# A change to a kernel

A Trainium2 kernel in Tile for eight cores. Each change is traced through the code before it is run; then its result is given, and at the end why.

## The inputs

From the reference program:

~~~python
kernel_name = 'mk_vit_tower_cls_d1_tok_img1024_r4_911b40'
~~~

The reference program's inputs, by name, type and shape, before any split over the cores:

~~~text
x: bfloat16 [32, 3, 256, 256]
cls_tok: bfloat16 [1, 1, 256]
L0_tok_scharr: bfloat16 [2, 1, 3, 3]
L0_attn_W1: bfloat16 [256, 1024]
L0_attn_b1: bfloat16 [1024]
L0_attn_W2: bfloat16 [256, 256]
L0_attn_b2: bfloat16 [256]
L0_attn_gamma: bfloat16 [256]
L0_attn_beta: bfloat16 [256]
L0_ffn_r1_w: bfloat16 [128, 262]
L0_ffn_r1_b: bfloat16 [128]
L0_ffn_r2_w: bfloat16 [32, 128]
L0_ffn_w_up: bfloat16 [32, 1024, 256]
L0_ffn_w_down: bfloat16 [32, 256, 512]
L0_ffn_a_up: bfloat16 [16, 256, 256]
L0_ffn_a_down: bfloat16 [16, 256, 128]
~~~

## The kernel

This version passes the check below. Parts that the changes do not touch are left out, as marked.

~~~python
import contextlib
from concourse import mybir
import concourse.bass as bass
from concourse.libnrt import PhysicalAddress, get_dma_mask_from_physical, logical_to_physical_core_id
F32 = mybir.dt.float32
F16 = mybir.dt.float16
BF = mybir.dt.bfloat16
I32 = mybir.dt.int32
A = mybir.ActivationFunctionType
O = mybir.AluOpType
X = mybir.AxisListType.X
SHARD = ("core_a", "core_b", "hbm")
ALL = [list(range(8))]
S = 257
CAP = 321
STEPS = (256, 32, 4, 1, 512, 64, 8, 1)
def input_shard_spec():
    return {
        "x": (SHARD, None, None, None),
        "L0_ffn_w_up": (SHARD, None, None),
        "L0_ffn_w_down": (SHARD, None, None),
        "L0_ffn_a_up": (SHARD, None, None),
        "L0_ffn_a_down": (SHARD, None, None),
    }
def kernel(tc, ins, outs):
    nc = tc.nc
    out = outs[0]
    V, P_, AC, T = nc.vector, nc.gpsimd, nc.scalar, nc.tensor
    pid = nc.sync.partition_id()
    xall = nc.dram_tensor("xall", [8, 9, 128, 256], F16)
    yall = nc.dram_tensor("yall", [4, 3, 8, 107, 256], BF)
    with (
        tc.tile_pool(name="c", bufs=1) as C,
        tc.tile_pool(name="big", bufs=1) as B,
        contextlib.ExitStack() as ES,
        contextlib.ExitStack() as ES2,
    ):
        B0 = B
        W = ES.enter_context(tc.tile_pool(name="wf", bufs=2))
        FA = ES.enter_context(tc.tile_pool(name="fa", bufs=1))
        scharr = ins["L0_tok_scharr"]
        kraw = C.tile([128, 18], BF, name="kraw")
        nc.sync.dma_start(out=kraw[:], in_=scharr[:].rearrange("a b c d -> (a b c d)").partition_broadcast(128))
        xt = {}
        def load_x(b):
            xt[b] = FA.tile([128, 3, 2, 256], BF, name="xt", bufs=3)
            nc.sync.dma_start(out=xt[b][:], in_=ins["x"][b].rearrange("c (t p) w -> p c t w", p=128))
        load_x(0)
        HT = FA.tile([128, 256], F16, name="HT")
        HW = FA.tile([128, 4, 2, 2, 32], F16, name="HW")
        b1v = C.tile([128, 256], BF, name="b1v")
        V.memset(b1v[:], 0.0)
        onesr = C.tile([128, 128], BF, name="onesr")
        ones = C.tile([128, 256], F32, name="ones")
        V.memset(ones[:], 1.0)
        xh = FA.tile([24, 3, 256], BF, name="xh")
# ... lines 57 to 63 left out
        w1 = C.tile([128, 2, 1024], BF, name="w1")
        nc.sync.dma_start(out=w1[:], in_=ins["L0_attn_W1"][:].rearrange("(a p) n -> p a n", p=128))
        vraw = C.tile([13, 128], BF, name="vraw")
# ... lines 67 to 70 left out
        clsb = C.tile([128, 256], BF, name="clsb")
# ... lines 72 to 75 left out
        w2b = C.tile([128, 2, 256], BF, name="w2b")
        nc.sync.dma_start(out=w2b[:], in_=ins["L0_attn_W2"][:].rearrange("(a p) n -> p a n", p=128))
        b2b = C.tile([128, 256], BF, name="b2b")
        nc.sync.dma_start(out=b2b[:], in_=ins["L0_attn_b2"][:].partition_broadcast(128))
        r1b = C.tile([128, 262], BF, name="r1b")
        nc.sync.dma_start(out=r1b[:], in_=ins["L0_ffn_r1_w"][:])
        r2b = C.tile([32, 128], BF, name="r2b")
        nc.sync.dma_start(out=r2b[:], in_=ins["L0_ffn_r2_w"][:])
        wuT = B.tile([128, 4, 2, 1024], BF, name="wuT")
        auT = B.tile([128, 2, 2, 256], BF, name="auT")
        wdT = B.tile([128, 4, 4, 256], BF, name="wdT")
        adT = B.tile([128, 2, 1, 256], BF, name="adT")
# ... lines 88 to 93 left out
        id32 = C.tile([128, 128], F32, name="id32")
# ... lines 95 to 98 left out
        sdn = C.tile([128, 128], F32, name="sdn")
        P_.affine_select(out=sdn[:], in_=ones[:, :128], pattern=[[1, 128]], compare_op=O.is_equal, fill=0.0, base=1, channel_multiplier=-1)
        sup = C.tile([128, 128], F32, name="sup")
        P_.affine_select(out=sup[:], in_=ones[:, :128], pattern=[[1, 128]], compare_op=O.is_equal, fill=0.0, base=-1, channel_multiplier=-1)
        P_.memset(HW[:], 0.0)
        kb = C.tile([128, 2, 3, 3], F32, name="kb")
        V.tensor_scalar(out=kb[:].rearrange("p a b c -> p (a b c)"), in0=kraw[:], scalar1=0.5, scalar2=None, op0=O.mult)
        bm = id32[:24, 0:24].rearrange("p (a h b) -> p a h b", a=3, h=2)
        for h, (ky, col) in enumerate(((0, 0), (2, 31))):
            hw3 = FA.tile([24, 4, 2, 3], F32, name=f"hw3{h}")
            P_.tensor_tensor(out=hw3[:], in0=bm[:, :, h, :].rearrange("p a b -> p b a").unsqueeze(2).to_broadcast([24, 4, 2, 3]), in1=kb[:24, :, ky, :].unsqueeze(1).to_broadcast([24, 4, 2, 3]), op=O.mult)
            hw1 = FA.tile([24, 4, 2], F32, name=f"hw1{h}")
# ... lines 111 to 113 left out
        hg_ = FA.tile([24, 256], F32, name="hg_")
        band = C.tile([128, 2, 3, 128], F16, name="band")
        bu = FA.tile([128, 2, 3, 128], F16, name="bu")
        bd = FA.tile([128, 2, 3, 128], F16, name="bd")
        gh = FA.tile([128, 4, 2, 258], F16, name="gh")
        gl = FA.tile([128, 4, 2, 258], F16, name="gl")
# ... lines 120 to 122 left out
        wz = FA.tile([128, 512], BF, name="wz")
# ... lines 124 to 131 left out
        def gray(b):
            g = W.tile([128, 2, 256], F32, name="g")
# ... lines 134 to 162 left out
        halfn = C.tile([128, 16], F32, name="halfn")
        P_.memset(halfn[:], -0.5)
        epsc = C.tile([128, 2, 2], F32, name="epsc")
        P_.memset(epsc[:, 0], 1e-5)
        P_.memset(epsc[:, 1], 0.0)
        expc = C.tile([128, 2, 2], F32, name="expc")
        P_.memset(expc[:, 0], -0.5)
        P_.memset(expc[:, 1], 0.5)
        vcb = C.tile([128, 256], F16, name="vcb")
        P_.memset(vcb[:], 0.0)
        scp = [C.tile([128, 256], F16, name=f"scp{i}") for i in range(2)]
        for t in scp:
            P_.memset(t[:], 0.0)
        rid = C.tile([128, 8, 4, 9], F32, name="rid")
        P_.memset(rid[:], 0.0)
        tiny = C.tile([128, 1], F32, name="tiny")
        P_.memset(tiny[:], 1e-6)
        vp = [C.tile([128, 2, 512], F16, name=f"vp{i}") for i in range(2)]
        for t in vp:
            P_.memset(t[:], 0.0)
        h2 = B.tile([128, 9, 256], F32, name="h2")
        xfb = B.tile([128, 9, 256], F16, name="xfb")
        P_.memset(xfb[:, 8, :], 0.0)
        P_.memset(h2[:, 8, :], 0.0)
        zc = C.tile([128, 2, 4], F16, name="zc")
        zc2 = C.tile([128, 2, 4], BF, name="zc2")
        with (
            tc.tile_pool(name="pg", bufs=2, space=bass.MemoryType.PSUM) as PG,
            tc.tile_pool(name="py", bufs=1, space=bass.MemoryType.PSUM) as PY,
            tc.tile_pool(name="psc", bufs=2, space=bass.MemoryType.PSUM) as PS,
            tc.tile_pool(name="pav", bufs=1, space=bass.MemoryType.PSUM) as PA,
        ):
            def pg(shape, dt=F32):
                return PG.tile(shape, dt, name="g")
            def py(shape, dt=F32):
                return PY.tile(shape, dt, name="y")
            def psx(shape, dt=F32):
                n = 1
                for d in shape[1:]:
                    n *= d
                t = PS.tile([128, 1024 if dt == F32 else 2048], dt, name="sp")
                f = t[:shape[0], :n]
                if len(shape) == 2:
                    return f
                if len(shape) == 3:
                    return f.rearrange("p (a b) -> p a b", a=shape[1])
                return f.rearrange("p (a b c) -> p a b c", a=shape[1], b=shape[2])
            def ln_stats(src, mv):
                st = W.tile([128, 6], F32, name="st")
                V.bn_stats(out=st[:], in_=src)
                V.bn_aggr(out=mv, in_=st[:])
            def rsq(dst, src, n, eps, np_=128):
                ve = W.tile([128, 4], F32, name="ve")
                V.tensor_scalar(out=ve[:np_, :n], in0=src, scalar1=eps, scalar2=None, op0=O.add)
                P_.tensor_tensor(out=dst, in0=ve[:np_, :n], in1=halfn[:np_, :n], op=O.pow)
            K = {}
            st_ = {}
            qm0 = []
            def front(b):
# ... lines 222 to 227 left out
                mv = W.tile([128, 2, 2], F32, name="mv1")
                for op in range(2):
                    j = b * 2 + op
                    pe_ = pg([128, 2, 256])
                    for oc in range(2):
                        n = 0
                        for gt in (gh, gl):
                            for kx in range(3):
                                T.matmul(pe_[:, oc, :], band[:, oc, kx, :], gt[:, b, op, kx:kx + 256], start=(n == 0 and oc == 0), stop=False, skip_group_check=True)
                                n += 1
                        if oc == 0:
                            yield
                    for oc in range(2):
                        cvi = T.matmul(pe_[96 * (1 - op):96 * (1 - op) + 32, oc, :], HW[:, b, 1 - op, oc, :], HT[:], start=False, stop=True, skip_group_check=True)
                    if b == 0 and op:
                        with tc.issue_after(cvi.ins):
                            wq = PS.tile([128, 1024], F32, name="sp")
                            for _ in range(10):
                                T.matmul(wq[:, :512], wz[:, :128], wz[:], start=True, stop=True, skip_group_check=True)
                    ab = W.tile([128, 2, 256], F32, name="ab")
                    AC.activation(out=ab[:], in_=pe_[:], func=A.Abs)
# ... lines 249 to 251 left out
                r1 = W.tile([128, 2], F32, name="r1")
# ... lines 253 to 255 left out
                for op in range(2):
                    xn = W.tile([128, 256], F16, name="xn")
# ... lines 258 to 260 left out
                xnT = W.tile([128, 2, 256], F16, name="xnT")
                V.tensor_copy(out=xnT[:], in_=px[:])
                fm = {}
                def proj(nm, base):
                    pp = pg([128, 2, 256])
                    d = W.tile([128, 2, 256], F16, name=nm + "T")
                    for t in range(2):
                        for a in range(2):
                            T.matmul(pp[:, t, :], w1[:, a, (base + t) * 128:(base + t + 1) * 128], xnT[:, a, :], start=(a == 0), stop=(a == 1))
                    for t in range(2):
                        AC.activation(out=d[:, t, :], in_=pp[:, t, :], func=A.Silu, bias=cols[:, base + t:base + t + 1])
                    fm[nm] = d
                yield
                proj("q", 4)
                qm = []
                for e in range(8):
                    t = W.tile([128, 2, 256], F16, name=f"qm{e}")
                    qi_ = V.tensor_scalar(out=t[:], in0=fm["q"][:], scalar1=pe[:, e:e + 1], scalar2=None, op0=O.mult)
                    if not qm0:
                        qm0.append(qi_)
                    qm.append(t)
                yield
                proj("k", 6)
                yield
                vpb = vp[b % 2]
                pp = pg([128, 2, 256])
                for kt in range(2):
                    for a in range(2):
                        T.matmul(pp[:, kt, :], xnT[:, a, kt * 128:(kt + 1) * 128], w1[:, a, 256:512], start=(a == 0), stop=False)
                    T.matmul(pp[:, kt, :], onesr[:], b1v[:], start=False, stop=True)
                for kt in range(2):
                    vw = bass.AP(vpb[:].tensor, vpb[:, kt, 0:1].offset, [list(vpb[:].ap[0]), [64, 8], [48, 2], [1, 16]])
                    AC.activation(out=vw, in_=pp[:, kt, :].rearrange("p (a e d) -> p a e d", a=8, e=2), func=A.Silu)
                yield
                proj("u", 0)
                if b:
                    for op in range(2):
                        P_.tensor_tensor(out=h2[:, b * 2 + op, :], in0=h2[:, b * 2 + op, :], in1=K["bW"][:], op=O.add)
                st_[b] = [fm, qm, vpb, None]
                yield
                ps_ = pg([16, 256])
                for a in range(2):
                    T.matmul(ps_[:], K["kcb"][:, a, :], fm["q"][:, a, :], start=(a == 0), stop=(a == 1))
                sc16 = scp[b % 2]
                AC.activation(out=sc16[:16], in_=ps_[:], func=A.Silu)
                st_[b][3] = sc16
                pq = pg([128, 2, 16])
                for kt in range(2):
                    for a in range(2):
                        T.matmul(pq[:, kt, :], fm["k"][:, a, kt * 128:(kt + 1) * 128], K["qcb"][:, a, :], start=(a == 0), stop=(a == 1))
                ac = W.tile([128, 2, 16], F16, name="ac")
                AC.activation(out=ac[:], in_=pq[:], func=A.Silu)
                yield
                pav = pg([16, 256])
                for kt in range(2):
                    vr_ = bass.AP(vpb[:].tensor, vpb[:, kt, 0:1].offset, [list(vpb[:].ap[0]), [64, 8], [48, 2], [1, 16]])
                    T.matmul(pav[:], ac[:, kt, :], vr_, start=(kt == 0), stop=(kt == 1))
                mav = W.tile([16, 256], F32, name="mav")
                V.tensor_tensor(out=mav[:], in0=pav[:], in1=mkr[:], op=O.mult)
                yield
                pz = pg([128, 2])
                for ht in range(2):
                    T.matmul(pz[:, ht:ht + 1], mav[:, ht * 128:(ht + 1) * 128], ones[:16, 0:1], start=True, stop=True, skip_group_check=True)
                avc = W.tile([128, 2], F32, name="avc")
                V.tensor_tensor(out=avc[:], in0=pz[:], in1=K["avcc"][:], op=O.add)
                V.tensor_tensor(out=zc[:, :, b], in0=avc[:], in1=K["pc"][:, 0:2], op=O.mult)
                yield
            wp = PS.tile([128, 1024], F32, name="sp")
            for _ in range(16):
                T.matmul(wp[:, :512], wz[:, :128], wz[:], start=True, stop=True, skip_group_check=True)
            frs = [front(b) for b in range(4)]
            id16 = C.tile([128, 128], F16, name="id16")
            V.tensor_copy(out=id16[:], in_=id32[:])
            idb = C.tile([128, 128], BF, name="idb")
# ... lines 335 to 337 left out
            v32 = C.tile([13, 128], F32, name="v32")
# ... lines 339 to 341 left out
            cols = C.tile([128, 13], F32, name="cols")
            V.tensor_copy(out=cols[:], in_=pt[:, :13])
            V.tensor_copy(out=h2[:, 8, :], in_=clsb[:])
            cmv = C.tile([128, 2], F32, name="cmv")
            ln_stats(h2[:, 8, :], cmv[:])
            crs = C.tile([128, 1], F32, name="crs")
            rsq(crs[:], cmv[:, 1:2], 1, 1e-5)
            xnc = C.tile([128, 256], F16, name="xnc")
# ... lines 350 to 352 left out
            mk = C.tile([128, 2, 16], F32, name="mk")
            o216 = ones[:, :32].rearrange("p (a b) -> p a b", a=2)
            P_.affine_select(out=mk[:], in_=o216, pattern=[[128, 2], [-16, 16]], compare_op=O.is_ge, fill=0.0, base=0, channel_multiplier=1)
            P_.affine_select(out=mk[:], in_=mk[:], pattern=[[-128, 2], [16, 16]], compare_op=O.is_ge, fill=0.0, base=15, channel_multiplier=-1)
            mkr = C.tile([16, 256], F32, name="mkr")
            P_.affine_select(out=mkr[:], in_=ones[:16, :], pattern=[[1, 256]], compare_op=O.is_ge, fill=0.0, base=0, channel_multiplier=-16)
            P_.affine_select(out=mkr[:], in_=mkr[:], pattern=[[-1, 256]], compare_op=O.is_ge, fill=0.0, base=15, channel_multiplier=16)
            pe = mk[:, 0, 0:8]
# ... lines 361 to 366 left out
            def prep():
                w2f = W.tile([128, 2, 256], F32, name="w2f", bufs=1)
                V.tensor_copy(out=w2f[:], in_=w2b[:])
                gw = W.tile([128, 2, 256], F32, name="gw", bufs=1)
                for a in range(2):
                    V.tensor_scalar(out=gw[:, a, :], in0=w2f[:, a, :], scalar1=cols[:, 8 + a:9 + a], scalar2=None, op0=O.mult)
                m256 = C.tile([128, 128], F32, name="m256")
# ... lines 374 to 377 left out
                Wy = C.tile([128, 2, 256], F16, name="Wy")
                for a in range(2):
                    V.tensor_tensor(out=Wy[:, a, :], in0=gw[:, a, :], in1=pt[:], op=O.subtract)
                cin16 = C.tile([128, 1], F16, name="cin16")
                P_.memset(cin16[:], 1.0 / 256)
                cinv = C.tile([128, 1], BF, name="cinv")
                P_.memset(cinv[:], 1.0 / 256)
                btr = W.tile([128, 2, 128], F32, name="btr", bufs=1)
# ... lines 386 to 390 left out
                bW = C.tile([128, 256], F32, name="bW")
# ... lines 392 to 395 left out
                r1s = W.tile([128, 2, 5], BF, name="r1s", bufs=1)
# ... lines 397 to 403 left out
                r1T = C.tile([128, 2, 128], F16, name="r1T")
                V.tensor_copy(out=r1T[:], in_=pt[:, :2, :])
                r1sT = C.tile([10, 128], BF, name="r1sT")
                V.tensor_copy(out=r1sT[:], in_=pt[:10, 2, :])
                r2f = W.tile([32, 128], F32, name="r2f")
# ... lines 409 to 411 left out
                r2T = C.tile([128, 32], F32, name="r2T")
# ... lines 413 to 420 left out
                def i2f(shape, pattern, base, cm, nm, np_=128):
                    ti = W.tile(shape, I32, name="it_" + nm, bufs=1)
                    P_.iota(ti[:np_], pattern=pattern, base=base, channel_multiplier=cm)
                    tf = C.tile(shape, F32, name=nm)
                    V.tensor_copy(out=tf[:np_], in_=ti[:np_])
                    return tf
                k7 = i2f([128, 7], [[1, 7]], 1, 0, "k7")
                iof = i2f([128, CAP], [[1, CAP]], 0, 0, "iof")
                io16 = C.tile([128, CAP], F16, name="io16")
                V.tensor_copy(out=io16[:], in_=iof[:])
                pidx = i2f([128, 1], [[0, 1]], 0, 1, "pidx")
                ge = W.tile([128, 3], F32, name="ge", bufs=1)
                for n, c in enumerate((32, 64, 96)):
                    V.tensor_scalar(out=ge[:, n:n + 1], in0=pidx[:], scalar1=float(c), scalar2=None, op0=O.is_ge)
                eb = C.tile([128, 1], F32, name="eb")
                V.tensor_reduce(out=eb[:], in_=ge[:], axis=X, op=O.add)
                ip = C.tile([128, 1], F32, name="ip")
                V.scalar_tensor_tensor(out=ip[:], in0=eb[:], scalar=-32.0, in1=pidx[:], op0=O.mult, op1=O.add)
                e321 = C.tile([128, 1], F32, name="e321")
                V.tensor_scalar(out=e321[:], in0=eb[:], scalar1=float(8 * CAP), scalar2=None, op0=O.mult)
                g8 = W.tile([128, 3], F32, name="g8", bufs=1)
                for n, c in enumerate((8, 16, 24)):
                    V.tensor_scalar(out=g8[:, n:n + 1], in0=ip[:], scalar1=float(c), scalar2=None, op0=O.is_ge)
                i8 = W.tile([128, 1], F32, name="i8", bufs=1)
                V.tensor_reduce(out=i8[:], in_=g8[:], axis=X, op=O.add)
                blk = C.tile([128, 128], F32, name="blk")
# ... lines 447 to 449 left out
                blk16 = C.tile([128, 128], F16, name="blk16")
                V.tensor_copy(out=blk16[:], in_=blk[:])
                sg7 = C.tile([128, 7], F32, name="sg7")
                P_.memset(sg7[:, 0:5], 1.0)
                P_.memset(sg7[:, 5:7], -1.0)
                need = C.tile([128, 7], F32, name="need")
                P_.memset(need[:, 0:5], float(CAP))
                P_.memset(need[:, 5:7], float(2 * CAP - 32 * 260))
                ks7 = W.tile([128, 7], F32, name="ks7", bufs=1)
                V.tensor_tensor(out=ks7[:], in0=k7[:], in1=sg7[:], op=O.mult)
                half7 = W.tile([128, 7], F32, name="half7", bufs=1)
                V.tensor_scalar(out=half7[:], in0=sg7[:], scalar1=-0.25, scalar2=0.25, op0=O.mult, op1=O.add)
                kst = C.tile([128, 8, 7], F32, name="kst")
# ... lines 463 to 465 left out
                need3 = C.tile([128, 7], F32, name="need3")
# ... lines 467 to 469 left out
                sgs = C.tile([128, 8, 7], F32, name="sgs")
                for n, st in enumerate(STEPS):
                    V.tensor_scalar(out=sgs[:, n, :], in0=sg7[:], scalar1=float(st), scalar2=None, op0=O.mult)
                tri = C.tile([128, 128], F32, name="tri")
                P_.affine_select(out=tri[:], in_=blk[:], pattern=[[1, 128]], compare_op=O.is_gt, fill=0.0, base=0, channel_multiplier=-1)
                v2 = W.tile([128, 2], F32, name="v2", bufs=1)
                V.tensor_tensor(out=v2[:, 0:1], in0=ip[:], in1=i8[:], op=O.add)
                V.scalar_tensor_tensor(out=v2[:, 1:2], in0=ip[:], scalar=8.0, in1=i8[:], op0=O.mult, op1=O.subtract)
                vm = C.tile([128, 4, 2], F16, name="vm")
# ... lines 479 to 481 left out
                svh = C.tile([128, 3], F32, name="svh")
                V.tensor_scalar(out=svh[:], in0=sv[:], scalar1=0.5, scalar2=None, op0=O.add)
                z260 = C.tile([128, 260], F32, name="z260")
# ... lines 485 to 488 left out
            def ychunks(zTv, zqv, np_, js, col0, al, al2):
# ... lines 490 to 503 left out
                s2 = W.tile([128, 2, 2], F32, name="s2")
                V.tensor_copy(out=s2[:np_, :n], in_=pst[:np_, :n])
                vr = W.tile([128, 2], F32, name="vr")
# ... lines 507 to 509 left out
                rz = W.tile([128, 2], F32, name="rz")
                P_.tensor_tensor(out=rz[:np_, :n], in0=vr[:np_, :n], in1=halfn[:np_, :n], op=O.pow)
                yield
                mv = W.tile([128, 2, 2], F32, name="mv2")
                for i, j in enumerate(js):
                    V.scalar_tensor_tensor(out=h2[:np_, j, :], in0=yp[:np_, i, :], scalar=rz[:np_, i:i + 1], in1=h2[:np_, j, :], op0=O.mult, op1=O.add)
                    st = W.tile([128, 6], F32, name="st")
                    V.bn_stats(out=st[:np_], in_=h2[:np_, j, :])
                    V.bn_aggr(out=mv[:np_, i, :], in_=st[:np_])
                ve = W.tile([128, 2, 2], F32, name="ve2")
                vei = V.tensor_tensor(out=ve[:np_, :, :n], in0=mv[:np_, :n, 1].unsqueeze(1).to_broadcast([np_, 2, n]), in1=epsc[:np_, :, :n], op=O.add)
                r2 = W.tile([128, 2, 2], F32, name="r2")
                P_.tensor_tensor(out=r2[:np_, :, :n], in0=ve[:np_, :, :n], in1=expc[:np_, :, :n], op=O.pow)
                mm = W.tile([128, 2, 2], F32, name="mm")
                with tc.issue_after(vei.ins) if j0 == 6 else contextlib.nullcontext():
                    V.tensor_reduce(out=mm[:np_, :n, 0:1], in_=hj, axis=X, op=O.min)
                    V.tensor_reduce(out=mm[:np_, :n, 1:2], in_=hj, axis=X, op=O.max)
                if np_ == 128:
                    yield
# ... lines 529 to 531 left out
                xf = W.tile([128, 2, 256], F32, name="xf", bufs=2)
                xl = W.tile([128, 2, 256], F16, name="xl")
# ... lines 534 to 542 left out
                sq = W.tile([128, 2, 256], BF, name="sq")
                AC.activation(out=sq[:np_, :n], in_=xfb[:np_, j0:j0 + n], func=A.Square)
                xT_ = W.tile([128, 2, 2, 256], F16, name="xT_", bufs=2)
# ... lines 546 to 549 left out
                rst = W.tile([128, 2, 5], F32, name="rst")
# ... lines 551 to 554 left out
                jk = W.tile([128, 256], BF, name="jk")
                for i in range(n):
                    V.tensor_scalar(out=jk[:np_], in0=sq[:np_, i, :], scalar1=1e-12, scalar2=0.0, op0=O.is_lt, op1=O.add, accum_out=rst[:np_, i, 4:5])
                rsb = W.tile([128, 2, 10], BF, name="rsb")
# ... lines 559 to 564 left out
                rsT = W.tile([10, 256], BF, name="rsT")
                V.tensor_copy(out=rsT[:, :w], in_=pr[:, :w])
                ph = al([128, 256])
                for hl in range(2):
                    for a in range(2):
                        T.matmul(ph[:, :w], K["r1T"][:, a, :], xT_[:, hl, a, :w], start=(hl == 0 and a == 0), stop=False)
                T.matmul(ph[:, :w], K["r1sT"][:], rsT[:, :w], start=False, stop=True)
                AC.copy(out=hid[:, col0:col0 + w], in_=ph[:, :w])
                yield
            def tail(b, zT, zq):
                for x in ychunks(lambda ht, i: zT[:, ht, i * 128:(i + 1) * 128], lambda ht, i: zq[:, ht, i * 128:(i + 1) * 128], 128, [2 * b, 2 * b + 1], b * 256, py if b < 3 else psx, pg if b < 3 else psx):
                    yield
                incx.append(cc.remote_dma_broadcast_einops(xall[:, 2 * b:2 * b + 2], xfb[:, 2 * b:2 * b + 2, :], remote_sem=cc.sems[b], repeat="R p a f -> S R a p f"))
            def scores(b, fills):
                fm, qm, vpb, _ = st_[b]
                av = PA.tile([128, 2, 256], F32, name="av")
                zT = W.tile([128, 2, 256], F16, name="zT")
                zq = W.tile([128, 2, 256], BF, name="zq")
                units = [(ht, kt, gp) for ht in range(2) for kt in range(2) for gp in range(2)]
                def sc(ht, kt, gp):
                    sp = PS.tile([128, 2, 2, 256], F32, name="sp")
                    for e in range(2):
                        for gi in range(2):
                            T.matmul(sp[:, gi, e, :], fm["k"][:, ht, kt * 128:(kt + 1) * 128], qm[4 * gp + 2 * gi + e][:, ht, :], start=True, stop=True, skip_group_check=True)
                    at = W.tile([128, 2, 2, 256], F16, name="at", bufs=4)
                    last[0] = AC.activation(out=at[:], in_=sp[:], func=A.Silu)
                    return at
                def fin_av(ht):
                    T.matmul(av[:, ht, :], K["vcb"][:, ht * 128:(ht + 1) * 128], st_[b][3][:], start=False, stop=True, skip_group_check=True)
                    V.tensor_tensor(out=zT[:, ht], in0=av[:, ht], in1=fm["u"][:, ht], op=O.mult)
                    if b == 3 and ht:
                        AC.activation(out=zq[:, ht], in_=zT[:, ht], func=A.Square)
                    else:
                        V.tensor_tensor(out=zq[:, ht], in0=zT[:, ht], in1=zT[:, ht], op=O.mult)
                if b == 0:
                    T.matmul(av[:].rearrange("p a q -> p (a q)"), wz[:, :128], wz[:], start=True, stop=False, skip_group_check=True)
                ats = {}
                def F():
                    for f in fills:
                        next(f, None)
                def avg(n):
                    ht, kt, _ = units[n]
                    for e in range(2):
                        for gg in range(4):
                            h = ht * 8 + gg * 2 + e
                            T.matmul(av[32 * gg:32 * gg + 32, ht, :], vpb[:, kt, h * 32:(h + 1) * 32], ats[n + gg // 2][:, gg % 2, e, :], start=(kt == 0 and e == 0 and b > 0), stop=False, skip_group_check=True)
                    if kt == 1 and b:
                        fin_av(ht)
                for n in range(8):
                    ats[n] = sc(*units[n])
                    if n:
                        F()
                    if n in (2, 4, 6):
                        avg(n - 2)
                        F()
                F()
                avg(6)
                if b == 0:
                    for f in fills:
                        for _ in f:
                            pass
                    for ht in range(2):
                        fin_av(ht)
                return tail(b, zT, zq)
            last = [None]
            incx = []
            hid = FA.tile([128, 1028], F32, name="hid")
            sall = B0.tile([128, 8, 4, 9], F32, name="sall")
            cc = ES2.enter_context(tc.collective(replica_groups=ALL, shared_outs=[xall[:], sall[:]], sems=6))
            def take(g, n):
                for _ in range(n):
                    next(g, None)
                    yield
            for _ in range(4):
                next(frs[1])
            def cls0():
                xcT = C.tile([128, 2, 16], F16, name="xcT")
# ... lines 642 to 651 left out
                pre = C.tile([128, 8], F32, name="pre")
                V.tensor_tensor(out=pre[:], in0=pt[:], in1=cols[:, 0:8], op=O.add)
                pc = C.tile([128, 8], F32, name="pc")
                AC.activation(out=pc[:], in_=pre[:], func=A.Silu)
                kcb = C.tile([128, 2, 16], F16, name="kcb")
                qcb = C.tile([128, 2, 16], F16, name="qcb")
                for a in range(2):
                    V.tensor_scalar(out=qcb[:, a, :], in0=mk[:, a, :], scalar1=pc[:, 4 + a:5 + a], scalar2=None, op0=O.mult)
                    V.tensor_scalar(out=kcb[:, a, :], in0=mk[:, a, :], scalar1=pc[:, 6 + a:7 + a], scalar2=None, op0=O.mult)
                yield
                pt = py([128, 128])
                T.matmul(pt[:], mkr[:, :128], mkr[:, :128], start=True, stop=True)
                bo = C.tile([128, 128], F32, name="bo")
                V.tensor_copy(out=bo[:], in_=pt[:])
                qk = C.tile([128, 2], F32, name="qk")
                V.tensor_tensor(out=qk[:], in0=pc[:, 4:6], in1=pc[:, 6:8], op=O.mult)
                yield
                pt = py([128, 2])
                T.matmul(pt[:], bo[:], qk[:], start=True, stop=True)
                scc = C.tile([128, 2], F32, name="scc")
                AC.activation(out=scc[:], in_=pt[:], func=A.Silu)
                avcc = C.tile([128, 2], F32, name="avcc")
# ... lines 674 to 676 left out
                for a in range(2):
                    T.matmul(pt[:], xcT[:, a, :], w1[:, a, 256:512], start=(a == 0), stop=False)
                T.matmul(pt[:], onesr[:, :16], b1v[:], start=False, stop=True)
                vcr = C.tile([16, 256], F32, name="vcr")
# ... lines 681 to 687 left out
            def clsgen():
                V.tensor_tensor(out=zc2[:], in0=zc[:], in1=zc[:], op=O.mult)
                for x in ychunks(lambda ht, i: zc[:, ht, :], lambda ht, i: zc2[:, ht, :], 4, [8], 1024, pg, pg):
                    yield
# ... lines 692 to 712 left out
            lg = FA.tile([128, 9, 32], F32, name="lg")
# ... lines 714 to 716 left out
            ssend = B.tile([128, 8, 4, 9], F32, name="ssend")
            V.memset(ssend[:], 0.0)
            ex = FA.tile([128, 9, 32], F32, name="ex")
            mk1 = B.tile([128, 9, 32], F32, name="mk1")
            mk2 = B.tile([128, 9, 32], F32, name="mk2")
            pr_ = FA.tile([128, 9, 32], F32, name="pr_")
            e2 = FA.tile([128, 9, 32], F32, name="e2")
            rt = FA.tile([128, 9, 32], F32, name="rt")
            mx = C.tile([128, 9], F32, name="mx")
            sm = C.tile([128, 9], F32, name="sm")
            rs = C.tile([128, 9], F32, name="rs")
            m2 = C.tile([128, 9], F32, name="m2")
            wt1 = C.tile([128, 9], F32, name="wt1")
            wt2 = C.tile([128, 9], F32, name="wt2")
            sv = ssend[:].rearrange("p c e j -> p (c e) j")
            sh = [128, 9, 32]
            def bcq(t, j0, j1):
                return t[:, j0:j1].unsqueeze(2).to_broadcast([128, j1 - j0, 32])
            def logits(j0, j1, c0, c1, after):
                gi_ = AC.activation(out=hid[:, c0:c1], in_=hid[:, c0:c1], func=A.Gelu, bias=cols[:, 12:13])
                tc.add_manual_dep(gi_.ins, after.ins.name, mybir.DependencyInfo(mybir.DependencyClass.NoSync, mybir.DependencyReason.DATA), reason="act table")
                pl = PA.tile([128, 512], F32, name="av")[:, :288].rearrange("p (j e) -> p j e", j=9) if j1 < 9 else pg([128, 9, 32])
# ... lines 739 to 749 left out
            def route(j0, j1, gi_):
# ... lines 751 to 753 left out
                tc.add_manual_dep(ei.ins, gi_.ins.name, mybir.DependencyInfo(mybir.DependencyClass.NoSync, mybir.DependencyReason.DATA), reason="act table")
# ... lines 755 to 769 left out
            de = AC.activation(out=W.tile([128, 1], F32, name="de")[:], in_=ones[:, 0:1], func=A.Exp)
            tc.add_manual_dep(de.ins, ga.ins.name, mybir.DependencyInfo(mybir.DependencyClass.NoSync, mybir.DependencyReason.DATA), reason="act table")
            route(0, 6, ga)
            dg = W.tile([128, 1], F32, name="dg")
            di = AC.activation(out=dg[:], in_=ones[:, 0:1], func=A.Gelu)
            tc.add_manual_dep(di.ins, ex_[0].ins.name, mybir.DependencyInfo(mybir.DependencyClass.NoSync, mybir.DependencyReason.DATA), reason="act table")
# ... lines 776 to 791 left out
        cbi = C.tile([128, 32], I32, name="cbi")
        P_.iota(cbi[:], pattern=[[107, 8], [0, 4]], base=0, channel_multiplier=0)
        cb = C.tile([128, 32], F32, name="cb")
        V.tensor_copy(out=cb[:], in_=cbi[:])
        cb_b = cb[:].unsqueeze(1).to_broadcast(sh)
        cbs = []
        for k, m in enumerate((mk1, mk2)):
            t = W.tile(sh, F32, name="tt", bufs=1)
            V.tensor_tensor(out=t[:], in0=m[:], in1=cb_b, op=O.mult)
            r = C.tile([128, 9], F32, name=f"cbs{k}")
# ... lines 802 to 805 left out
        W = ES.enter_context(tc.tile_pool(name="wb", bufs=2))
        B = ES.enter_context(tc.tile_pool(name="bb", bufs=1))
        Sx = B.tile([128, 260], F32, name="Sx")
        idx = B.tile([107, 4, 3], I32, name="idx")
        ridr = B.tile([128, 32, 9], F32, name="ridr")
        with (
            tc.tile_pool(name="pg2", bufs=2, space=bass.MemoryType.PSUM) as PG,
            tc.tile_pool(name="pq2", bufs=4, space=bass.MemoryType.PSUM) as PQ,
            tc.tile_pool(name="pw", bufs=2, space=bass.MemoryType.PSUM) as PW,
        ):
            pS = PG.tile([128, 260], F32, name="g")
            clp = W.tile([4, 4, 32], F32, name="clp", bufs=1)
            V.memset(clp[:], 0.0)
            V.tensor_copy(out=clp[:, :, 0:8], in_=sall[0:4, :, :, 8].rearrange("p r e -> p e r"))
            for g in range(2):
                sg_ = W.tile([128, 4, 4, 8], F32, name="sg_")
# ... lines 822 to 825 left out
            f1i = B.tile([128, 260], I32, name="f1i")
            V.tensor_scalar(out=f1i[:], in0=pS[:], scalar1=2048.0, scalar2=None, op0=O.mult)
            f1 = B.tile([128, 260], F16, name="f1")
            V.tensor_copy(out=f1[:], in_=f1i[:])
            lo = B.tile([128, 1], F32, name="lo")
            V.memset(lo[:], 0.0)
            wd0 = PW.tile([128, 512], F32, name="w")
            def busy(n, rhs=None):
                for _ in range(n):
                    T.matmul(wd0[:, :256], wuT[:, 0, 0, 0:128], wuT[:, 0, 0, 0:256] if rhs is None else rhs[:, :256], start=True, stop=True, skip_group_check=True)
            def search(f, lo, its, warm=False):
                base = W.tile([128, 7], F32, name="thr")
                V.scalar_tensor_tensor(out=base[:], in0=K["sg7"][:], scalar=lo[:, 0:1], in1=K["kst"][:, its[0], :], op0=O.mult, op1=O.add)
                thr = base
                for it in its:
                    nd, na = (2, 1) if STEPS[it - 1] == 4 and it else (5, 2)
                    cnt = W.tile([128, 7], F16, name="cnt")
                    if nd < 5:
                        V.memset(cnt[:], 0.0)
                    with nc.allow_low_precision(reason="counts up to 260 are exact in fp16"):
                        for k in range(5, 5 + na):
                            jk4 = W.tile([128, 260], BF, name="jk4")
                            AC.activation(out=jk4[:], in_=f[:], func=A.Sign, bias=thr[:, k:k + 1], accum_out=cnt[:, k:k + 1])
                        for k in range(nd):
                            jk3 = W.tile([128, 260], F16, name="jk3")
                            V.tensor_scalar(out=jk3[:], in0=f[:], scalar1=thr[:, k:k + 1], scalar2=0.0, op0=O.is_ge, op1=O.add, accum_out=cnt[:, k:k + 1])
                    nx = it + 1
                    if nx in its:
                        base = W.tile([128, 7], F32, name="base")
                        V.scalar_tensor_tensor(out=base[:], in0=K["sg7"][:], scalar=lo[:, 0:1], in1=K["kst"][:, nx, :], op0=O.mult, op1=O.add)
                    pt = PG.tile([128, 7], F32, name="g")
# ... lines 857 to 859 left out
                    gj = W.tile([128, 7], F32, name="gj")
                    jn = W.tile([128, 1], F32, name="jn")
                    need = K["need"] if nd == 5 else K["need3"]
                    V.scalar_tensor_tensor(out=gj[:], in0=pt[:], scalar=1.0, in1=need[:], op0=O.mult, op1=O.is_ge, accum_out=jn[:])
                    if nx in its:
                        thr = W.tile([128, 7], F32, name="thr")
# ... lines 866 to 868 left out
            d = B.tile([128, 260], F32, name="d")
# ... lines 870 to 872 left out
            f2 = B.tile([128, 260], F16, name="f2")
            V.tensor_copy(out=f2[:], in_=f1i[:])
            lo2 = B.tile([128, 1], F32, name="lo2")
# ... lines 876 to 879 left out
            rt_ = B.tile([128, 260], F32, name="rt_")
            V.tensor_scalar(out=rt_[:], in0=Sx[:], scalar1=0.0, scalar2=None, op0=O.is_gt)
            m = B.tile([128, 260], F32, name="m")
            tot = B.tile([128, 1], F32, name="tot")
            V.scalar_tensor_tensor(out=m[:], in0=f2[:], scalar=lo2[:, 0:1], in1=rt_[:], op0=O.is_ge, op1=O.mult, accum_out=tot[:])
            po = PG.tile([128, 1], F32, name="g")
            T.matmul(po[:], K["tri"][:], tot[:], start=True, stop=True)
            busy(8)
            cum = B.tile([128, 260], F32, name="cum")
            V.tensor_tensor_scan(out=cum[:], data0=m[:], data1=K["z260"][:], initial=0.0, op0=O.add, op1=O.add)
            oe = B.tile([128, 2], F32, name="oe")
            V.tensor_copy(out=oe[:, 0:1], in_=po[:])
            V.tensor_tensor(out=oe[:, 1:2], in0=oe[:, 0:1], in1=tot[:], op=O.add)
            ohA = B.tile([128, CAP], F16, name="ohA")
            V.tensor_scalar(out=ohA[:], in0=K["io16"][:], scalar1=oe[:, 0:1], scalar2=None, op0=O.is_ge)
            oh = B.tile([128, CAP], F16, name="oh")
            V.scalar_tensor_tensor(out=oh[:], in0=K["io16"][:], scalar=oe[:, 1:2], in1=ohA[:], op0=O.is_lt, op1=O.mult)
            Pr = B.tile([128, 260], F16, name="Pr")
            AC.activation(out=Pr[:], in_=cum[:], func=A.Identity, bias=oe[:, 0:1])
            pv = PG.tile([128, 3, 8], F32, name="g")
            for t in range(3):
                T.matmul(pv[:107, t, :], oh[:, t * 107:(t + 1) * 107], K["vm"][:].rearrange("p e v -> p (e v)"), start=True, stop=True, skip_group_check=True)
            cc_ = B.tile([128, 4, 3], F32, name="cc_")
            pvs = B.tile([128, 3, 8], F32, name="pvs")
            V.tensor_copy(out=pvs[:107], in_=pv[:107])
            pvv = pvs[:107].rearrange("p t (e v) -> p e t v", v=2)
            pvm = B.tile([128, 4, 3], F32, name="pvm")
            V.tensor_scalar(out=pvm[:107], in0=pvv[:, :, :, 1], scalar1=128.0, scalar2=-3712.0, op0=O.mult, op1=O.add)
            idx0 = []
            g1 = B.tile([128, 4, 3], F32, name="g1")
            g2 = B.tile([128, 4, 3], F32, name="g2")
            for e in range(4):
                for t in range(3):
                    pq_ = PQ.tile([128, 260], F32, name="q")
                    T.matmul(pq_[:107, :], oh[32 * e:32 * e + 32, t * 107:(t + 1) * 107], Pr[32 * e:32 * e + 32, :], start=True, stop=True)
                    if t == 1 or (t == 2 and e % 2):
                        jk5 = W.tile([128, 260], BF, name="jk5")
                        cs_ = W.tile([128, 1], F32, name="cs_")
                        AC.activation(out=jk5[:107], in_=pq_[:107, :], func=A.Sign, scale=-1.0, bias=K["svh"][:107, t:t + 1], accum_out=cs_[:107])
                        V.tensor_scalar(out=cc_[:107, e, t:t + 1], in0=cs_[:107], scalar1=0.5, scalar2=130.0, op0=O.mult, op1=O.add)
                    else:
                      with tc.issue_after(idx0[0].ins) if e else contextlib.nullcontext():
                        jk6 = W.tile([128, 260], BF, name="jk6")
                        V.tensor_scalar(out=jk6[:107], in0=pq_[:107, :], scalar1=K["sv"][:107, t:t + 1], scalar2=0.0, op0=O.is_le, op1=O.add, accum_out=cc_[:107, e, t:t + 1])
                c_ = cc_[:107, e]
                with tc.issue_after(idx0[0].ins) if e else contextlib.nullcontext():
                    h_ = W.tile([107, 3], F32, name="h_")
# ... lines 927 to 936 left out
        with (
            tc.tile_pool(name="pu", bufs=4, space=bass.MemoryType.PSUM) as PU,
            tc.tile_pool(name="pt", bufs=1, space=bass.MemoryType.PSUM) as PT,
            tc.tile_pool(name="pd", bufs=3, space=bass.MemoryType.PSUM) as PD,
        ):
            yes = [B.tile([107, 3, 256], BF, name=f"ye{e}") for e in range(4)]
            with tc.collective(replica_groups=ALL, shared_outs=[yall[:], ridr[:]], sems=2) as cc:
# ... lines 944 to 947 left out
                wd_ = PD.tile([128, 512], F32, name="d")
                def warm(n):
                    for _ in range(n):
                        T.matmul(wd_[:], wuT[:, 0, 0, 0:128], wuT[:, 0, 0, 0:512], start=True, stop=True, skip_group_check=True)
                def gather(e):
                    xgs[e] = []
                    for t in range(3):
                        xg = W.tile([107, 256], F16, name="xg", bufs=12)
                        P_.indirect_dma_start(out=xg[:], out_offset=None, in_=xflat, in_offset=bass.IndirectOffsetOnAxis(ap=idx[:, e, t:t + 1], axis=0))
                        xgs[e].append(xg)
                def rows(e, t):
                    if t == 0:
                        ptxs[e] = PT.tile([128, 2, 512], F16, name="ptx")
                    for a in range(2):
                        T.transpose(ptxs[e][:, a, t * 108:t * 108 + 107], xgs[e][t][:, a * 128:(a + 1) * 128], id16[:107, :107])
                def evac(e):
                    xTs[e] = W.tile([128, 2, CAP], BF, name="xT")
                    V.tensor_copy(out=xTs[e][:].rearrange("p a (t s) -> p a t s", t=3), in_=ptxs[e][:, :, :324].rearrange("p a (t s) -> p a t s", t=3)[:, :, :, :107])
                def up(e, t):
                    xT = xTs[e]
                    if t == 0:
                        has[e] = W.tile([128, 5, CAP], BF, name="ha")
                    ha = has[e]
                    pgt = PU.tile([128, CAP], F32, name="u")
                    put = PU.tile([128, CAP], F32, name="u")
# ... lines 973 to 978 left out
                    sg = W.tile([128, CAP], BF, name="sg", bufs=3)
# ... lines 980 to 985 left out
                def down(e, t, ks):
                    if ks[0] == 0:
                        pds[e, t] = PD.tile([128, 512], F32, name="d")[:107, :256]
                    for k in ks:
                        rw = wdT[:, e, k, :] if k < 4 else adT[:, e // 2, 0, :]
                        T.matmul(pds[e, t], has[e][:, k, t * 107:(t + 1) * 107], rw, start=(k == 0), stop=(k == 4))
                    if ks[-1] == 4:
                        AC.copy(out=yes[e][:, t, :], in_=pds[e, t])
                        incs.append(cc.remote_dma_broadcast_einops(yall[e, t], yes[e][:, t, :], remote_sem=cc.sems[0], repeat="R p f -> S R p f"))
                def rids():
                    pr1 = B.tile([128, 260], F32, name="pr1")
                    V.tensor_scalar(out=pr1[:], in0=cum[:], scalar1=oe[:, 0:1], scalar2=None, op0=O.add)
                    kp_ = B.tile([128, 260], F32, name="kp_")
                    V.scalar_tensor_tensor(out=kp_[:], in0=pr1[:], scalar=float(CAP), in1=m[:], op0=O.is_le, op1=O.mult)
                    yield
                    for c in (107.0, 214.0):
                        th_ = W.tile([128, 260], F32, name="th_")
# ... lines 1003 to 1009 left out
                    for g in range(2):
                        pt = PD.tile([128, 512], F32, name="d")
# ... lines 1012 to 1014 left out
                    pt = PD.tile([128, 512], F32, name="d")
# ... lines 1016 to 1049 left out
        for k, (mkk, wt) in enumerate(((mk1, wt1), (mk2, wt2))):
            t = W.tile(sh, F32, name="tt")
            V.tensor_tensor(out=t[:], in0=mkk[:], in1=ridr[:].rearrange("p x j -> p j x"), op=O.mult)
            r = C.tile([128, 9], F32, name=f"rr{k}")
            V.tensor_reduce(out=r[:], in_=t[:], axis=X, op=O.add)
            kp = C.tile([128, 9], F32, name=f"kp{k}")
# ... lines 1056 to 1058 left out
            i_ = C.tile([128, 9], I32, name=f"ii{k}")
            V.tensor_tensor(out=i_[:], in0=r[:], in1=cbs[k][:], op=O.add)
            ii.append(i_)
        fin = B.tile([128, 9, 256], BF, name="fin")
        evs = [B.tile([128, 8, 256], BF, name=f"ev{j}") for j in range(9)]
        groups = ((0,), (1, 2), (3, 4), (5, 6), (7,), (8,))
        with tc.collective(replica_groups=ALL, shared_outs=[t[:] for t in evs], sems=9) as cc:
            for grp in groups:
                for j in grp:
                    n = 128 if j < 8 else 4
                    gs = []
                    for k in range(2):
                        gt = W.tile([128, 256], BF, name=f"gt{k}", bufs=4)
# ... lines 1072 to 1100 left out
~~~

## The check

Each version is built for the chip and then run in the instruction-level simulator with its race detector on. The run must end, and the outputs must be finite and agree with the reference within bounds. A version can fail by a data race, a semaphore race, a deadlock, NaN or inf, wrong values, a read of memory that it has not written, or a refusal by the build. The simulator fills memory that was never written with NaN and refuses most reads of bytes that still belong to an earlier tile. Tile gives a tile its slot at its first write; tiles of one tag take their slots in the order in which the code first writes them, while other ready work may be reordered; a deadlock over slots is found when the kernel is built. The race detector takes semaphore waits and drains, with what follows from them, as order. Queue order serves between TensorE's matmuls and transposes, except in the row-tile case below; on another engine it does not order a compute instruction's write after an earlier compute instruction's read, whatever the distance. It also counts as data races, when nothing orders them, two engines on one PSUM bank and 32-partition quadrant, reads included; two matmuls from different row tiles of one tiling mode into one bank and quadrant; and two Pool instructions in which different Q7 cores both read or both write the same 16 partitions, the cores being counted from each operand's start partition. A wait on an engine's compute instruction covers its earlier compute instructions. Most reads of SBUF or PSUM bytes last written under another tensor's name are refused, padding included.

## Change 1, to the kernel above

~~~diff
--- before.py
+++ after.py
@@ -273,7 +273,7 @@
                 yield
                 proj("q", 4)
                 qm = []
-                for e in range(8):
+                for e in range(2):
                     t = W.tile([128, 2, 256], F16, name=f"qm{e}")
                     qi_ = V.tensor_scalar(out=t[:], in0=fm["q"][:], scalar1=pe[:, e:e + 1], scalar2=None, op0=O.mult)
                     if not qm0:
@@ -357,7 +357,8 @@
             mkr = C.tile([16, 256], F32, name="mkr")
             P_.affine_select(out=mkr[:], in_=ones[:16, :], pattern=[[1, 256]], compare_op=O.is_ge, fill=0.0, base=0, channel_multiplier=-16)
             P_.affine_select(out=mkr[:], in_=mkr[:], pattern=[[-1, 256]], compare_op=O.is_ge, fill=0.0, base=15, channel_multiplier=16)
-            pe = mk[:, 0, 0:8]
+            pe = C.tile([128, 2], F32, name="pe")
+            V.tensor_reduce(out=pe[:], in_=mk[:, 0, 0:8].rearrange("p (g e) -> p e g", e=2), axis=X, op=O.add)
             next(frs[0])
             for _ in range(3):
                 next(frs[0])
@@ -580,12 +581,11 @@
                 av = PA.tile([128, 2, 256], F32, name="av")
                 zT = W.tile([128, 2, 256], F16, name="zT")
                 zq = W.tile([128, 2, 256], BF, name="zq")
-                units = [(ht, kt, gp) for ht in range(2) for kt in range(2) for gp in range(2)]
-                def sc(ht, kt, gp):
+                units = [(ht, kt, e) for ht in range(2) for kt in range(2) for e in range(2)]
+                def sc(ht, kt, e):
                     sp = PS.tile([128, 2, 2, 256], F32, name="sp")
-                    for e in range(2):
-                        for gi in range(2):
-                            T.matmul(sp[:, gi, e, :], fm["k"][:, ht, kt * 128:(kt + 1) * 128], qm[4 * gp + 2 * gi + e][:, ht, :], start=True, stop=True, skip_group_check=True)
+                    for g in (0, 2, 1, 3):
+                        T.matmul(sp[:, g // 2, g % 2, :], fm["k"][32 * g:32 * g + 32, ht, kt * 128:(kt + 1) * 128], qm[e][32 * g:32 * g + 32, ht, :], start=True, stop=True, skip_group_check=True)
                     at = W.tile([128, 2, 2, 256], F16, name="at", bufs=4)
                     last[0] = AC.activation(out=at[:], in_=sp[:], func=A.Silu)
                     return at
@@ -607,7 +607,7 @@
                     for e in range(2):
                         for gg in range(4):
                             h = ht * 8 + gg * 2 + e
-                            T.matmul(av[32 * gg:32 * gg + 32, ht, :], vpb[:, kt, h * 32:(h + 1) * 32], ats[n + gg // 2][:, gg % 2, e, :], start=(kt == 0 and e == 0 and b > 0), stop=False, skip_group_check=True)
+                            T.matmul(av[32 * gg:32 * gg + 32, ht, :], vpb[:, kt, h * 32:(h + 1) * 32], ats[n + e][:, gg // 2, gg % 2, :], start=(kt == 0 and e == 0 and b > 0), stop=False, skip_group_check=True)
                     if kt == 1 and b:
                         fin_av(ht)
                 for n in range(8):
~~~

### Trace

1. Hunks in order.
 - `front`: `for e in range(8)` becomes `range(2)`. Tags `qm2` to `qm7` of pool W vanish; `qm` has length 2.
 - Setup: `pe` was a slice of `mk`; now it is a C tile [128, 2] F32 filled by a VectorE `tensor_reduce`.
 - `sc`: units become (ht, kt, e). Four matmuls of K=128 become four of K=32 on partition slices `32 * g:32 * g + 32`, in the order g = 0, 2, 1, 3, into `sp[:, g // 2, g % 2, :]`. This touches PSUM pool `psc`, tag `sp`, two slots of 4 KiB.
 - `avg`: the index into `ats` becomes `ats[n + e][:, gg // 2, gg % 2, :]`.

2. First the mask. Does `pe` hold what the two products need?
 - The two `affine_select` calls leave mk[p, a, h] = 1 where 16h <= p + 128a <= 16h + 15. For a = 0 and h = 0..7, head h covers partitions 16h..16h+15.
 - The rearrange `"p (g e) -> p e g", e=2` splits h = 2g + e and reduces over the innermost axis, g.
 - At p = 0, head 0 gives g=0, e=0, so pe = (1, 0). At p = 16, head 1 gives e=1, so pe = (0, 1). At p = 127, head 7 gives g=3, e=1, so pe = (0, 1).
 - Hence pe[p, e] = 1 exactly when (p // 16) % 2 == e. Every row is 0 or 1, exact in F32.

3. Who writes `pe` before it is read?
 - The `tensor_reduce` writes all 128 rows and both columns. It stands after both selects on `mk` and before the printed `next(frs[0])`.
 - The reader `scalar1=pe[:, e:e + 1]` runs inside the generator, with e = 0 and 1 only, so column 1 is the last one.
 - The Pool-to-Vector dependency on `mk` is one that Tile tracks from accesses. The operands are F32 in SBUF, a free-axis reduction, and the output starts at partition 0. This is legal for VectorE.
 - The pointer scalar and `fm["q"][:]` both start at partition 0, so no quadrant difference arises.

4. Are the removed tags referenced anywhere printed? `qm` travels through `st_[b] = [fm, qm, vpb, None]` to `scores`, which now indexes `qm[e]` with e in {0, 1}. `qm0` still receives its first instruction at e = 0. Six F16 tags of 1 KiB, two slots each, leave pool W, so its SBUF use falls. Lines inside `front` are partly left out and are not guessed at.

5. Do the new products compute the same scores?
 - For group g, the contraction runs over partitions 32g..32g+31 of `fm["k"]` and `qm[e]`. Those hold heads 2g and 2g+1 of half ht.
 - The mask in `qm[e]` keeps partitions 32g+16e..32g+16e+15, which is head 2g + e.
 - g=0, e=0 is head 0, formerly `qm[0]`. g=3, e=1 is head 7, formerly `qm[7]`. The former terms outside 32 rows were products with zero.
 - Values agree.

6. Does `avg` pick the right block?
 - Units are listed with e innermost: n=0 is (0,0,0), n=1 is (0,0,1), n=2 is (0,1,0), and n=7 is (1,1,1).
 - `avg(0)` runs when n = 2, after ats[0] and ats[1] exist. It reads `ats[0 + e][:, gg // 2, gg % 2, :]`, which is group gg, head 2gg + e, while h = ht*8 + gg*2 + e matches.
 - `avg(6)` reads ats[6] and ats[7] after the loop. `at` has bufs=4; before n=4 writes slot 0, `avg(0)` and, in that trip, `ats[4] = sc(...)` stand in code order after it. The number of live `at` tiles is unchanged from the old pairing.

7. Are the operands legal for TensorE? Both SBUF operands start at 32g in {0, 32, 64, 96}, with 32 rows each, both F16. Output is 128 partitions by 256 F32 columns, 1 KiB, inside one bank. Each matmul has start and stop set, and its group is complete in one instruction. A later `first_mm` in the same bank clears bits but not data, so completed columns keep their values. The build has no printed reason to object.

8. Which banks do the four matmuls hit?
 - `sp` is [128, 2, 2, 256] F32. The second axis has a stride of 512 F32, or 2 KiB, one bank. The third selects a 1 KiB half of it.
 - g=0 writes bank A columns 0..255, from array rows 0..31.
 - g=2 writes bank B columns 0..255, from rows 64..95.
 - g=1 writes bank A columns 256..511, from rows 32..63.
 - g=3 writes bank B columns 256..511, from rows 96..127.
 - Every one covers all 128 output partitions, hence all four quadrants.

9. So g=0 and g=1 are two matmuls of one tiling mode (32 rows by 128 columns), in different row tiles, into one bank and all its quadrants. Does anything order them?
 - No semaphore lies between them. The only reader of `sp` is `AC.activation(out=at[:], in_=sp[:], func=A.Silu)`, traced after all four; it waits on TensorE, and TensorE waits on nothing between g=0 and g=1. The slot release that `sp` needs is met before its first write, at g=0.
 - The Trainium skill's PSUM page says that different row tiles may not access one bank at the same time, that the ISA does not restrict it, and that software must synchronise. It also reports a collision error for such a pair.
 - Disjoint columns do not help, since the rule goes by bank and quadrant.

10. Does the order 0, 2, 1, 3 separate them?
 - It places one matmul on the other bank between them. The skill's TensorE page measures matmuls in distinct row groups as starting about 4 ns apart, while 256 columns take over 100 ns. With g=2 in a third row tile, g=1 can begin while g=0 still streams.
 - In-order completion does not make the writes disjoint in time.
 - Within a tensor, Tile gives two TensorE instructions queue order only, and queue order does not serve across row tiles of one tiling mode in one bank and quadrant under the check. The same holds for g=2 and g=3 in bank B.

11. Does it recur, and is any other place affected? The four matmuls run for each of 8 units in each of the four `scores` calls, with no condition, and the first trip n=0 of b=0 already meets it. Between units, the next use of a slot waits on the activation of two units earlier, so those pairs are ordered. The `av` matmuls keep K=128 and column tiles in separate quadrants, so they are not newly at risk. The later `pq_` matmuls, which also slice 32 rows, each write their own PSUM tile.

12. Weighing: mask, indices, lifetimes and operand rules close, so wrong values and a build refusal are unlikely. The unordered row-tile pair in one bank stands on every schedule, starting with the first `sc(0, 0, 0)`. The forecast is a data race on a bank of `sp`, between the matmuls of g=0 and g=1.

Verdict before the run: it fails with a data race (chance of passing: 4 in 100).

### Result

The version failed with a data race.

~~~text
concourse.bass_interp.WorkerRaceCondition: Worker process crashed during simulation: 1 (exit code 1), 2 (exit code 1), 3 (exit code 1), 4 (exit code 1), 5 (exit code 1), 6 (exit code 1), 7 (exit code 1), 8 (exit code 1)
Worker 1 raised bass_rust.PsumBankConflict: PSUM bank conflict (core 0): PE WRITE(sp_492) and the earlier PE WRITE(sp_492) both use PSUM bank 3, partitions 0-31, and nothing orders them: the earlier instruction is PE instruction #187 and engine PE is only synchronized with PE instructions through #172. PSUM collision: two Tensor Engine matmuls from different row tiles (stationary operands at SBUF partitions 0 and 32, tiling mode 32x128) write the same PSUM bank quadrant (partitions 0-127 and 0-127) without ordering. The PE array runs different row tiles of one tiling mode concurrently; on trn2 [cut]
Prior Instruction I-493 :  PE Matmult wait:S[DVE_88]>=83 out=[dt.float32@sp_492_set:[[1024, 128], [1, 256]]] in=[dt.float16@qm0_410_set:[[512, 32], [1, 256]], dt.float16@kT_415_set:[[512, 32], [1, 128]]] start_tensor_calc=True stop_tensor_calc=True tile_size=(32, 128) tile_position=(0, 0) ldweights=False  layer=timed_kernel
Current Instruction I-495 :  PE Matmult out=[dt.float32@sp_492_set+256:[[1024, 128], [1, 256]]] in=[dt.float16@qm0_410_set+16384:[[512, 32], [1, 256]], dt.float16@kT_415_set+16384:[[512, 32], [1, 128]]] start_tensor_calc=True stop_tensor_calc=True tile_size=(32, 128) tile_position=(32, 0) ldweights=False  layer=timed_kernel
Prior Instruction Traceback:
File "kernel.py", line 704, in kernel
nt = scores(b, fills)
File "kernel.py", line 614, in scores
ats[n] = sc(*units[n])
File "kernel.py", line 588, in sc
T.matmul(sp[:, g // 2, g % 2, :], fm["k"][32 * g:32 * g + 32, ht, kt * 128:(kt + 1) * 128], qm[e][32 * g:32 * g + 32, ht, :], start=True,
~~~

## Trying a fix

Step 9: the message's I-493 and I-495 are `sc`'s matmuls for g=0 and g=1, tile positions (0, 0) and (32, 0), both in bank 3 through `sp_492`. Each bank needs one row tile; all eight banks are allocated, so both masks `e` of a group must share its bank.

~~~diff
--- before.py
+++ after.py
@@ -582,9 +582,11 @@
                 zT = W.tile([128, 2, 256], F16, name="zT")
                 zq = W.tile([128, 2, 256], BF, name="zq")
-                units = [(ht, kt, e) for ht in range(2) for kt in range(2) for e in range(2)]
-                def sc(ht, kt, e):
+                units = [(ht, kt, gp) for ht in range(2) for kt in range(2) for gp in range(2)]
+                def sc(ht, kt, gp):
                     sp = PS.tile([128, 2, 2, 256], F32, name="sp")
-                    for g in (0, 2, 1, 3):
-                        T.matmul(sp[:, g // 2, g % 2, :], fm["k"][32 * g:32 * g + 32, ht, kt * 128:(kt + 1) * 128], qm[e][32 * g:32 * g + 32, ht, :], start=True, stop=True, skip_group_check=True)
+                    for e in range(2):
+                        for gi in range(2):
+                            g = 2 * gp + gi
+                            T.matmul(sp[:, gi, e, :], fm["k"][32 * g:32 * g + 32, ht, kt * 128:(kt + 1) * 128], qm[e][32 * g:32 * g + 32, ht, :], start=True, stop=True, skip_group_check=True)
                     at = W.tile([128, 2, 2, 256], F16, name="at", bufs=4)
                     last[0] = AC.activation(out=at[:], in_=sp[:], func=A.Silu)
@@ -608,5 +610,5 @@
                         for gg in range(4):
                             h = ht * 8 + gg * 2 + e
-                            T.matmul(av[32 * gg:32 * gg + 32, ht, :], vpb[:, kt, h * 32:(h + 1) * 32], ats[n + e][:, gg // 2, gg % 2, :], start=(kt == 0 and e == 0 and b > 0), stop=False, skip_group_check=True)
+                            T.matmul(av[32 * gg:32 * gg + 32, ht, :], vpb[:, kt, h * 32:(h + 1) * 32], ats[n + gg // 2][:, gg % 2, e, :], start=(kt == 0 and e == 0 and b > 0), stop=False, skip_group_check=True)
                     if kt == 1 and b:
                         fin_av(ht)
~~~

Bank `gi` of each `sp` tile now takes only row tile 2gp + gi, for both masks, so queue order serves inside it. Reuse of a slot waits for the activation that read it. `avg` finds head 2gg + e at ats[n + gg // 2], bank gg % 2, half e. Tile counts and PSUM space stay the same. The remaining risk is a second fault behind the first, such as a left-out use of `pe`; the build already accepted that tile, so the risk weighs little. Chance of passing: 88 in 100.

The patched version passed the check.

The run confirms the whole patch under the check; the patched version was not run on a chip. It cures the fault: both writes into a bank of `sp` now come from one row tile, with no wait added. It keeps the two masks and the 32-row products. It gives up only the four row tiles per unit, since a unit now uses two. No other printed place needs mending. Two words before the patch, "needs" and "must", are stronger than the rule: a wait between two row tiles would order them too, and a bank may also pair other products of one row tile, such as those of the two `kt`.

## Why change 1 failed

The deciding rule is in the check's text and on the Trainium skill's PSUM page: different row tiles of one tiling mode may not access one bank and quadrant unordered. Before the change all four products took 128 contraction rows, so one row tile spanned the array and queue order was enough.

A chip would be harmed too: the PSUM page measured such TensorE pairs raising error 1004 at four or more columns, and these write 256.

The trace in hindsight. The cause reached is the real one; steps 8 to 10 decided it. One sentence of step 6 is wrong as it stands: it reads as if `avg(0)` came in code order after the write of slot 0 at n=4, while `avg(0)` runs in trip n=2, before that write, which is the order the slot's reuse needs. Its conclusion on lifetimes holds. Step 4 left unseen lines of `front` aside; nothing rested on them. The failing run says nothing on the values in steps 2, 5 and 6, since it stopped first. The patched version keeps the `pe` and `qm` arithmetic of steps 2 and 5 and passed; the index `ats[n + e]` of step 6 is replaced there, so no run tested it to the end.

To carry over. When matmuls are cut to fewer contraction rows to use row tiles, list for each PSUM bank and quadrant which row tiles write it; two of one tiling mode that nothing orders can collide there, whatever columns they use and even with another bank's matmul issued between.
